# A change to a kernel

A Trainium2 kernel in Tile. Each change is traced through the code before it is run; then its result is given, and at the end why.

## The inputs

The reference program's inputs, by name, type and shape:

~~~text
x: float32 [3125, 256]
src: int32 [53125]
dst: int32 [53125]
edge_attr_3: float32 [53125, 3]
edge_type_8: int32 [53125]
L0_gnn_Wl1: float32 [256, 256]
L0_gnn_Wr1: float32 [256, 256]
L0_gnn_att1: float32 [4, 64]
L0_gnn_b1: float32 [256]
L0_gnn_Wl2: float32 [256, 256]
L0_gnn_Wr2: float32 [256, 256]
L0_gnn_att2: float32 [1, 256]
L0_gnn_b2: float32 [256]
L0_ffn_W_fx: float32 [256, 512]
L0_ffn_b_fx: float32 [512]
L0_ffn_W_x: float32 [256, 512]
L0_ffn_b_x: float32 [512]
L0_ffn_W_slice: float32 [64, 64]
L0_ffn_b_slice: float32 [64]
L0_ffn_W_q: float32 [64, 64]
L0_ffn_W_k: float32 [64, 64]
L0_ffn_W_v: float32 [64, 64]
L0_ffn_W_out: float32 [512, 256]
L0_ffn_b_out: float32 [256]
L0_ffn_temperature: float32 [1, 8, 1, 1]
L1_gnn_weight: float32 [8, 256, 256]
L1_gnn_h_bias: float32 [256]
L1_gnn_loop_weight: float32 [256, 256]
L1_ffn_W_gat: float32 [256, 16]
L1_ffn_att_src: float32 [4, 4]
L1_ffn_att_dst: float32 [4, 4]
L1_ffn_b_gat: float32 [16]
L1_ffn_ln_gamma: float32 [16]
L1_ffn_ln_beta: float32 [16]
L1_ffn_W1: float32 [4, 256, 512]
L1_ffn_b1: float32 [4, 512]
L1_ffn_W2: float32 [4, 512, 256]
L1_ffn_b2: float32 [4, 256]
L1_ffn_edge_index: int32 [2, 65536]
L2_gnn_W1: float32 [256, 256]
L2_gnn_b1: float32 [256]
L2_gnn_W2: float32 [256, 256]
L2_gnn_b2: float32 [256]
L2_ffn_router_w: float32 [32, 256]
L2_ffn_router_b: float32 [32]
L2_ffn_W1: float32 [32, 256, 64]
L2_ffn_b1: float32 [32, 64]
L2_ffn_W2: float32 [32, 64, 256]
L2_ffn_b2: float32 [32, 256]
L3_gnn_W: float32 [256, 256]
L3_gnn_a_src: float32 [8, 32]
L3_gnn_a_dst: float32 [8, 32]
L3_gnn_edge_W: float32 [256, 3]
L3_gnn_edge_b: float32 [256]
L3_gnn_bias: float32 [256]
L3_ffn_Wg: float32 [256, 8]
L3_ffn_bg: float32 [8]
L3_ffn_W1: float32 [8, 256, 1024]
L3_ffn_b1: float32 [8, 1024]
L3_ffn_W2: float32 [8, 1024, 256]
L3_ffn_b2: float32 [8, 256]
~~~

## The kernel

This version passes the check below. Parts that the changes do not touch are left out, as marked.

~~~python
import itertools
import math
from contextlib import ExitStack
from types import SimpleNamespace
import concourse.bass as bass
import concourse.tile as tile
from concourse import mybir
from concourse._compat import with_exitstack
from concourse.masks import make_identity
F32 = mybir.dt.float32
BF16 = mybir.dt.bfloat16
I32 = mybir.dt.int32
AF = mybir.ActivationFunctionType
ALU = mybir.AluOpType
AX = mybir.AxisListType
PSUM = bass.MemoryType.PSUM
DRAM = bass.MemoryType.DRAM
P = 128
D = 256
KD = D // P
N = 3125
NT = (N + P - 1) // P
NP = NT * P
LAST = N - (NT - 1) * P
BIG = 1.0e30
# ... lines 26 to 33 left out
def parts(tc, a, k, X, XNT):
    nc = tc.nc
    dram, ident, ident_b, lane, ones = k.dram, k.ident, k.ident_b, k.lane, k.ones
# ... lines 37 to 88 left out
    def edge_places(name, keep, sp, sw, pp, src, dst, parts, extra):
        n_edges = dst.shape[0]
        J = n_edges // parts
        T = n_edge_tiles(n_edges)
        words = 8 if extra else 2
        TW = -(-T // WG) * WG
# ... lines 95 to 109 left out
        past = sp.tile([parts, J], F32, name="past")
        nc.vector.tensor_scalar(past, d_i, float(N), None, op0=ALU.is_ge)
        nc.vector.scalar_tensor_tensor(w_f, past, 1000.0, w_f, op0=ALU.mult, op1=ALU.add)
# ... lines 113 to 121 left out
        before = sp.tile([P, P], F32, name="before")
# ... lines 123 to 140 left out
        nc.vector.tensor_scalar(pos, w_f, float(NT), DROPPED, op0=ALU.is_ge, op1=ALU.mult)
# ... lines 142 to 211 left out
    def gather(pool, table, width, idx, name="g"):
        g = pool.tile([P, width], F32, name=name)
        gather.last = nc.gpsimd.indirect_dma_start(out=g, out_offset=None, in_=table,
                                                  in_offset=bass.IndirectOffsetOnAxis(ap=idx, axis=0))
        return g
# ... lines 217 to 222 left out
    def softmax_edges(T, rec, win, table, width, H, C1, dst_feat, dst_w, logits, M, O, psum,
# ... lines 224 to 226 left out
        with tc.tile_pool(name="eg", bufs=LAG * STEPS + 2) as eg, \
                tc.tile_pool(name="ew", bufs=LAG * STEPS) as ew:
# ... lines 229 to 231 left out
            def steps(t):
# ... lines 233 to 239 left out
                pen = ew.tile([P, P], BF16, name="pen")
# ... lines 241 to 255 left out
                pb = psum.tile([P, H, P], F32, name="pb", bufs=2 if nb == 1 else 1)
# ... lines 257 to 286 left out
                if H == 1:
                    last = nc.vector.scalar_tensor_tensor(ob, ob, ex[:, 1:2], ag, op0=ALU.mult, op1=ALU.add)
# ... lines 289 to 297 left out
    def sum_edges(T, rec, win, table, idx_word, acc, width, count=False):
# ... lines 299 to 357 left out
    def moe(E, F, gates, w1, b1, w2, b2):
        FC = F // P
        with tc.tile_pool(name="mw", bufs=2) as mw, tc.tile_pool(name="mc", bufs=1) as mc:
# ... lines 361 to 364 left out
            gt = rows_t(mc, gates, E, "gt")
# ... lines 366 to 391 left out
    def gatv2(wl, wr, att, H, rec, win, T, O):
        C = D // H
        table = dram.tile([NP, H * (C + 1)], F32, name=f"gat{H}")
        with tc.tile_pool(name="gp", bufs=1) as gp:
# ... lines 396 to 406 left out
            with tc.tile_pool(name="gw", bufs=2) as gw, tc.tile_pool(name="gps", bufs=2, space=PSUM) as gps:
# ... lines 408 to 456 left out
    def layer_slices():
        H, C, INNER = 8, 64, 512
        PR = H // 2
        with tc.tile_pool(name="sc", bufs=1) as sc, tc.tile_pool(name="sk", bufs=2) as sk:
# ... lines 461 to 530 left out
            with tc.tile_pool(name="atp", bufs=1, space=PSUM) as atp:
                for c in range(PR):
# ... lines 533 to 542 left out
                    for w, nm in ((wq, "qt"), (wk, "kt")):
                        ps = atp.tile([P, P], F32, name="a_ps", bufs=2)
                        nc.tensor.matmul(ps, w, tbt, start=True, stop=True)
                        s_ = sk.tile([P, P], F32, name=nm)
# ... lines 547 to 592 left out
    def layer_rgcn(rec, win, T, deg):
        R = 8
        layernorm()
        table = dram.tile([R * NP, D], F32, name="rel")
        with tc.tile_pool(name="rc", bufs=1) as rc, tc.tile_pool(name="rw", bufs=2) as rw:
# ... lines 598 to 603 left out
            acc = rc.tile([P, NT, D + 1], F32, name="acc")
# ... lines 605 to 654 left out
    def layer_gat_moe(rec, win, T):
        H, C = 4, 4
        HC = H * C
        WID = H * (C + 1) + H
        layernorm()
        table = dram.tile([NP, WID], F32, name="gmoe")
        with tc.tile_pool(name="gc", bufs=1) as gc:
# ... lines 662 to 697 left out
    def layer_gcn(rec, win, T, deg):
        with tc.tile_pool(name="nc_", bufs=1) as cp, tc.tile_pool(name="ncw", bufs=2) as cw:
# ... lines 700 to 702 left out
            acc = cp.tile([P, NT, D], F32, name="acc")
            def conv(i):
                table = dram.tile([NP, D], F32, name=f"gcn{i}")
# ... lines 706 to 718 left out
            for t in range(NT):
                nc.vector.scalar_tensor_tensor(h[:, t, :], acc[:, t, :], dinv[:, t : t + 1], b1,
                                               op0=ALU.mult, op1=ALU.add)
                sq = cw.tile([P, D], F32, name="sq")
# ... lines 723 to 729 left out
            for t in range(NT):
# ... lines 731 to 733 left out
                nc.vector.tensor_add(X[:, t, :], X[:, t, :], acc[:, t, :])
    def layer_switch():
        E, H = 32, 64
        PR = E // 2
        with tc.tile_pool(name="wc", bufs=1) as wc:
# ... lines 739 to 752 left out
            with tc.tile_pool(name="wr", bufs=1) as wr:
                lg = wr.tile([P, NT, E], F32, name="lgs")
                with tc.tile_pool(name="wrp", bufs=2, space=PSUM) as wrp:
                    for t in range(NT):
                        ps = wrp.tile([P, E], F32, name="lg_ps")
                        node_matmul(ps, t, rw, slice(0, E))
# ... lines 759 to 762 left out
            pen = wc.tile([E, NP], F32, name="pens")
            nc.vector.tensor_scalar(pen, pt, -1.0, BIG, op0=ALU.add, op1=ALU.mult)
            with tc.tile_pool(name="wps", bufs=3, space=PSUM) as wps, tc.tile_pool(name="wh", bufs=2) as wh:
                for c, n in CHUNKS:
                    ht = wh.tile([P, PR, 512], F32, name="hts")
                    for q in range(PR):
# ... lines 769 to 772 left out
                        nc.tensor.matmul(ps[:, :n], sel[:, 2 * q : 2 * q + 2, :].rearrange("e s h -> e (s h)"),
                                         pen[:, c : c + n], start=False, stop=True)
# ... lines 775 to 783 left out
    def layer_gat_attr(rec, win, T):
        H, C = 8, 32
        WID = H * (C + 1) + H
        layernorm()
        table = dram.tile([NP, WID], F32, name="gattr")
        with tc.tile_pool(name="ac", bufs=1) as ac:
# ... lines 790 to 800 left out
            nc.vector.memset(M, -BIG)
            with tc.tile_pool(name="aw", bufs=3) as aw, tc.tile_pool(name="aps", bufs=2, space=PSUM) as aps:
                for t in range(NT):
                    ps = aps.tile([P, D], F32, name="h_ps")
                    node_matmul(ps, t, w, slice(0, D))
# ... lines 806 to 815 left out
                    nc.sync.dma_start(table[t * P : (t + 1) * P, :], tb)
            with tc.tile_pool(name="ape", bufs=1, space=PSUM) as ape:
# ... lines 818 to 833 left out
                softmax_edges(T, rec, win, table, WID, H, C + 1, HD, D + H, logits, M, O, ape)
# ... lines 835 to 843 left out
    def layer_moe():
        E = 8
        with tc.tile_pool(name="fc", bufs=1) as fc:
# ... lines 847 to 849 left out
            with tc.tile_pool(name="fps", bufs=2, space=PSUM) as fps:
                for t in range(NT):
                    ps = fps.tile([P, E], F32, name="lg_ps")
                    node_matmul(ps, t, wg, slice(0, E))
# ... lines 854 to 857 left out
def general(tc, a, out, k):
    nc = tc.nc
    with tc.tile_pool(name="gconst", bufs=1) as const:
        X = const.tile([P, NT, D], F32, name="X")
        XNT = const.tile([P, KD, NP], F32, name="XNT")
# ... lines 863 to 866 left out
        def main_extra(sp, rec, rec_i, s_i, J):
# ... lines 868 to 870 left out
            nc.vector.scalar_tensor_tensor(ty, ty, float(NP), s_i, op0=ALU.mult, op1=ALU.add)
# ... lines 872 to 892 left out
E = 53125
# ... lines 894 to 896 left out
C4 = 4
def profile():
# ... lines 899 to 901 left out
        p.append(p[-1] * mean / i)
    ks = []
    for g in range(NT):
        d = 1
        while True:
            tail = max(1.0 - sum(p[:d]), 0.0)
            c = N * tail
            if (c < 1e-3) if g == 0 else (c + 4.0 * math.sqrt(c * (1.0 - tail)) <= P * g):
                break
            d += 1
        ks.append(d)
    return ks
KS = profile()
# ... lines 915 to 920 stand in the diff
R1W = 568
R1S = R1W + 16
RC = 16
RSUB = 144
R2W = 520
KR = [n - 1 for n in KS]
OFFR = [sum(KR[:g]) for g in range(NT)]
TOTR = sum(KR)
W4 = D + 4
W1 = D + 1
RR = 2 * W4 + D
def index(ap):
    return bass.IndirectOffsetOnAxis(ap=ap, axis=0)
def gather(nc, out_, table, idx):
    return nc.gpsimd.indirect_dma_start(out=out_, out_offset=None, in_=table, in_offset=index(idx))
def scatter(tc, group, table, idx, in_, **bounds):
    s = tc.nc.gpsimd.indirect_dma_start(out=table, out_offset=index(idx), in_=in_, in_offset=None, **bounds)
    tc.declare_no_dep(s.ins, group=group, reason="each node has a row of its own")
    tc.add_to_no_dep_group(group, s.ins)
def pipeline(tc, seq, bufs, lead, fetch, steps, tail, beside=None, pace=2):
    at = SimpleNamespace(fetched=0, step=0, live=0, tails=[])
    n = len(seq)
    def turn():
        for _ in range(2):
            if at.fetched < n and at.live < bufs and at.fetched <= at.step + lead:
                fetch(*seq[at.fetched])
                at.fetched += 1
                at.live += 1
        ended = None
        if at.step < at.fetched or at.fetched == n:
            for j, step in enumerate(steps):
                i = at.step - j
                if 0 <= i < n:
                    done = step(*seq[i])
                    if j == len(steps) - 1:
                        at.live -= done or 0
# ... lines 957 to 959 left out
        for t in list(at.tails):
            done = next(t, None)
            if done is None:
                at.tails.remove(t)
            else:
                at.live -= done
        if ended:
            at.tails.append(ended)
        if beside:
            for _ in range(pace):
                next(beside, None)
    with tc.manual_schedule():
        while at.fetched < n:
            turn()
    while at.step < n + len(steps) - 1 or at.tails:
# ... lines 975 to 997 left out
def by_degree(tc, k, pool, psum, name, cls, total, slots, record, table, bad):
    nc = tc.nc
    R, M = cls.shape[0], cls.shape[1]
    cls_f = pool.tile([P, DC], F32, name="cls_f")
    nc.gpsimd.iota(cls_f, pattern=[[1, DC]], base=0, channel_multiplier=0, allow_small_or_imprecise_dtypes=True)
    before = pool.tile([P, P], F32, name="before")
# ... lines 1004 to 1026 left out
    nc.vector.tensor_scalar_add(bb, bb, float(total - 1))
# ... lines 1028 to 1043 left out
    for g in range(NT - 1, -1, -1):
        nc.gpsimd.memset(least[:, slots[g] + 1 : slots[g] + 2], float(total - P * g))
# ... lines 1046 to 1049 left out
    for t in range(M):
        scatter(tc, name, table, rank_i[:, t : t + 1], nrec[:, t, :])
        for _ in range(4):
            yield 0
def route_keys(tc, a, k, pool, bad):
    nc = tc.nc
    k.keys_d = k.dram.tile([P, RJ + P], I32, name="keys_d")
    k.route_n = k.dram.tile([P, 1], F32, name="route_n")
# ... lines 1058 to 1067 left out
    nc.vector.tensor_scalar(here, d_i, float(N), None, op0=ALU.is_lt)
# ... lines 1069 to 1071 left out
    nc.vector.tensor_scalar(bad, n, float(R1W - RQ - 1), None, op0=ALU.is_gt)
# ... lines 1073 to 1094 left out
def prologue(tc, a, k):
    nc, dram, ident, ones = tc.nc, k.dram, k.ident, k.ones
    f = parts(tc, a, k, None, None)
    k.rec_d = dram.tile([E + 48, RW], F32, name="rec_d")
    k.perm_d = dram.tile([NP, 4], F32, name="perm_d")
    k.T1 = dram.tile([NP, W4], F32, name="T1")
    k.R1 = dram.tile([NP, RR], F32, name="R1")
    with tc.tile_pool(name="pr", bufs=1) as pr, tc.tile_pool(name="prw", bufs=3) as prw, \
            tc.tile_pool(name="prp", bufs=1, space=PSUM) as prp, \
# ... lines 1104 to 1108 left out
        X = pr.tile([P, NT, D], F32, name="X0")
# ... lines 1110 to 1150 left out
        nc.vector.tensor_scalar(real, n_f, float(N), None, op0=ALU.is_lt)
# ... lines 1152 to 1159 left out
        for _ in by_degree(tc, k, pr, lambda n: prp.tile([P, P], F32, name="s_ps", bufs=2)[:, :n], "perm", cls,
# ... lines 1161 to 1216 left out
def quick(ctx: ExitStack, tc: tile.TileContext, a: dict, out: bass.AP, k):
    nc, dram, ident, ones = tc.nc, k.dram, k.ident, k.ones
    q = ctx.enter_context(tc.tile_pool(name="q", bufs=1))
    X = q.tile([P, NT, D], F32, name="X")
# ... lines 1221 to 1226 left out
    recs_i = recs.bitcast(I32)
    pen = q.tile([P, TOT], F32, name="pen")
    relz = q.tile([P, TOT], I32, name="relz")
    live = q.tile([P, TOT], F32, name="live")
# ... lines 1231 to 1238 left out
    def table_of(name, width, rows=NP + 1):
        t = dram.tile([rows, width], F32, name=name)
        nc.sync.dma_start(t[NP : NP + 1, :], zero[:, :width])
        return t
# ... lines 1243 to 1249 left out
    def norm_pieces(pool, psum, gs, into=None, then=()):
# ... lines 1251 to 1253 left out
        var, s_, r = (pool.tile([P, n], F32, name="ln_" + k_) for k_ in ("var", "s", "r"))
# ... lines 1255 to 1276 left out
    def normed(pool, psum, gs, into=None):
        for _ in norm_pieces(pool, psum, gs, into):
            pass
    def token_tables(name, choices, n_exp, rows):
        T = (choices * NP + n_exp * (rows - 1)) // rows
        tin, tout = (dram.tile([T * rows, D], F32, name=f"{name}_{s}") for s in ("in", "out"))
# ... lines 1283 to 1295 left out
    def expert_places(pool, psum, ohs, n_exp, rows, T, pos_i):
# ... lines 1297 to 1304 left out
        before = pool.tile([P, P], F32, name="pl_before")
# ... lines 1306 to 1316 left out
        nc.vector.tensor_scalar_add(n_i, cps[:, 0, :], float(rows - 1))
# ... lines 1318 to 1324 left out
        nc.vector.tensor_scalar(base, base, float(rows), -1.0, op0=ALU.mult, op1=ALU.add)
# ... lines 1326 to 1331 left out
        TW = -(-T // WG) * WG
# ... lines 1333 to 1335 left out
        past = pool.tile([1, TW, n_exp], F32, name="pl_past")
        nc.vector.tensor_tensor(past, tile_no[:, :, None].to_broadcast([1, TW, n_exp]),
                                ends[0:1, None, :].to_broadcast([1, TW, n_exp]), ALU.is_ge)
        win_f = pool.tile([1, TW], F32, name="pl_winf")
        nc.vector.tensor_reduce(win_f, past, AX.X, ALU.add)
        win = pool.tile([1, TW], I32, name="pl_win")
        nc.vector.tensor_scalar_min(win, win_f, float(n_exp - 1))
# ... lines 1343 to 1347 left out
    def in_turns(T, steps, beside=None, pace=None):
        with tc.manual_schedule():
            for s in range(T + max(d for _, d in steps)):
# ... lines 1351 to 1353 left out
                if beside:
                    for _ in range(pace(s)):
                        next(beside, None)
            if beside:
                for _ in beside:
                    pass
    def chunks(g, own=0):
        n = KS[g] + own
        return [(c, min(C4, n - c)) for c in range(0, n, C4)]
    def all_chunks(own=0):
        return [(g, c, n, c + n == KS[g] + own) for g in range(NT) for c, n in chunks(g, own)]
    def weigh(pool, psum, g, L, H, tiles, own=0):
        K = KS[g] + own
        by_head = L.rearrange("p k h -> p h k")
        nc.vector.tensor_add(L[:, : KS[g], :], L[:, : KS[g], :],
                             pen[:, OFF[g] : OFF[g] + KS[g], None].to_broadcast([P, KS[g], H]))
        mx = pool.tile([P, H], F32, name="mx")
        nc.vector.tensor_reduce(mx, by_head, AX.X, ALU.max)
        if not own:
            nc.vector.tensor_scalar_max(mx, mx, -0.5 * BIG)
# ... lines 1374 to 1378 left out
        acc = psum.tile([P, D], F32, name="acc", bufs=2)
        held = []
        def summed():
            for c, n, wv in held:
                for s in range(n):
                    nc.tensor.matmul(acc, ident, wv[:, s, :], start=(c + s == 0), stop=(c + s == K - 1))
            held.clear()
        todo = list(zip(chunks(g, own), tiles))
        per = 2 if len(todo) > 6 else 1
        for i in range(0, len(todo), per):
            made = []
            for (c, n), t in todo[i : i + per]:
                wv = pool.tile([P, C4, D], F32, name="wv", bufs=4)
# ... lines 1392 to 1403 left out
        weighed[g] = acc, den
        yield 0
    weighed = {}
    def gat(H, table, own_rows, att, gp, mp, sp, psum, opened, finish, beside=None):
        W = D + H
        st = {}
        def fetch(g, c, n, last):
# ... lines 1411 to 1414 left out
            t = st[g].tiles[c] = gp.tile([P, C4, W], F32, name="gt")
            for s in range(n - last):
                gather(nc, t[:, s, :], table, recs_i[:, OFF[g] + c + s, 0:1])
        def own(g, c, n, last):
            if c == 0:
                opened(g)
                st[g].L = sp.tile([P, KS[g] + 1, H], F32, name="L", bufs=4)
            if last:
                nc.scalar.copy(st[g].tiles[c][:, n - 1, :], st[g].R[:, 0, :])
        def add(g, c, n, last):
            m = st[g].m = mp.tile([P, C4, W], F32, name="m")
            nc.vector.tensor_add(m[:, :n, :], st[g].tiles[c][:, :n, :], st[g].R[:, 1:2, :].to_broadcast([P, n, W]))
            nc.scalar.activation(m[:, :n, :D], m[:, :n, :D], AF.Abs)
            ms[g, c] = m
# ... lines 1429 to 1434 left out
        def tail(g):
            yield from weigh(sp, psum, g, st[g].L, H, list(st[g].tiles.values()), own=1)
            st.pop(g)
            yield from finish(g, *weighed.pop(g))
        pipeline(tc, all_chunks(1), gbufs, 8, fetch, (own, add, score), tail, beside)
    def plain_sum(table, idx, gp, psum, start, tail, beside=None):
        accs, tiles = {}, {}
        def fetch(g, c, n, last):
            t = tiles[g, c] = gp.tile([P, C4, D], F32, name="gt")
            for s in range(n):
                gather(nc, t[:, s, :], table, idx[:, OFF[g] + c + s : OFF[g] + c + s + 1])
        def add(g, c, n, last):
            if c == 0:
                accs[g] = psum.tile([P, D], F32, name="acc", bufs=2)
                start(accs[g], g)
            t = tiles.pop((g, c))
            for s in range(n):
# ... lines 1452 to 1460 stand in the diff
            at = -(-at // P) * P
# ... lines 1462 to 1480 stand in the diff
        nc.vector.scalar_tensor_tensor(t, t, -1.0, firsts[:, :, 0], op0=ALU.mult, op1=ALU.mult)
        nc.vector.tensor_scalar(t, t, j_f, None, op0=ALU.add)
    def edge_places(pool):
        src = pool.tile([P, TOT], I32, name="ep_s")
        nc.vector.tensor_copy(src, recs_i[:, :, 0])
        part = pool.tile([P, TOT], I32, name="ep_p")
        pb = pool.tile([P, 2, TOT], F32, name="ep_pb")
        nc.vector.tensor_single_scalar(part, src, P - 1, op=ALU.bitwise_and)
        nc.vector.tensor_copy(pb[:, 0, :], part)
        nc.vector.tensor_single_scalar(src, src, 7, op=ALU.logical_shift_right)
# ... lines 1491 to 1498 stand in the diff
        W = wp.tile([P, TB, 2, P], F32, name="em_w")
        nc.vector.memset(W, 512.0)
        for g, (w, n, at) in enumerate(TILES):
            e = w * KS[g]
            full, rest = P // w, P % w * KS[g]
            rows = slots_of(g).rearrange("(s m) -> s m", s=2)
            r = at % P
            nc.sync.dma_start(W[r : r + full, at // P, :, :e],
                              rows[:, : full * e].rearrange("s (i e) -> i s e", e=e))
            if rest:
                nc.sync.dma_start(W[r + full : r + n, at // P, :, :rest],
                                  rows[:, full * e :].rearrange("s (i e) -> i s e", i=1))
        columns = wp.tile([P, 256], BF16, name="em_c")
        nc.gpsimd.iota(columns, pattern=[[1, 256]], base=0, channel_multiplier=0,
                       allow_small_or_imprecise_dtypes=True)
        cols = wp.tile([P, TB, 2, P], BF16, name="em_cols")
# ... lines 1515 to 1521 left out
    def one_hots(pool, cols, columns, g):
        w, n, at = TILES[g]
        e, z = w * KS[g], w * NT
        part = pool.tile([e, n, P], BF16, name="em_p")
        block = pool.tile([e, n, z], BF16, name="em_b")
        m = slice(at % P, at % P + n)
        for t, s, c in ((part, 0, P), (block, 1, z)):
            nc.vector.tensor_tensor(t, columns[:e, None, :c].to_broadcast([e, n, c]),
                                    cols[:e, at // P, s, m][:, :, None].to_broadcast([e, n, c]), ALU.is_equal)
        return part, block
    def edge_blocks(psum, g, part, block, A):
        w, n, _ = TILES[g]
        z = w * NT
        for i in range(0, n, 2):
            ps = psum.tile([P, 2, 256], F32, name="em_ps", bufs=3)
            m = min(2, n - i)
            for j in range(m):
                nc.tensor.matmul(ps[:, j, :z], part[:, i + j, :], block[:, i + j, :], start=True, stop=True)
# ... lines 1540 to 1548 left out
    sorted1 = dram.tile([P, R1S], F32, name="sorted1")
    pieces_d = dram.tile([RQ, 2, P], I32, name="pieces_d")
    csr_d = dram.tile([RQ * R2W + 48, 1], I32, name="csr_d")
    perm2_d = dram.tile([NP, 4], F32, name="perm2_d")
# ... lines 1553 to 1580 left out
    def route_pieces(pool):
        pieces = pool.tile([RQ, 2, P], I32, name="rp_at")
        nc.sync.dma_start(pieces, pieces_d)
        G = pool.tile([RQ, P, RC], F32, name="rp_g")
        for i in range(P):
            gather(nc, G[:, i, :], sorted1.rearrange("p (j o) -> (p j) o", o=1), pieces[:, 0, i : i + 1])
        return pieces, G
    def route_merge(pool, psum, pieces, G):
# ... lines 1589 to 1599 left out
        nc.gpsimd.memset(lim[:, 0:1], float(RC))
        nc.gpsimd.memset(lim[:, 1:5], float(RSUB))
        nc.gpsimd.memset(lim[:, 5:6], float(R2W - 26))
# ... lines 1603 to 1652 left out
        for i in range(4):
            part = G[:, i * P // 4 : (i + 1) * P // 4, :].rearrange("q p c -> q (p c)")
            yield from in_order(nc, part, whole[:, i * RSUB : (i + 1) * RSUB], RSUB // 8)
# ... lines 1656 to 1660 left out
        nc.vector.tensor_scalar(at_f, at[:, :26], 0.0, float(R2W - 1), op0=ALU.max, op1=ALU.min)
# ... lines 1662 to 1675 left out
        pads = pool.tile([NP - N, 4], F32, name="rm_pads")
# ... lines 1677 to 1694 left out
    with tc.tile_pool(name="gg", bufs=gbufs) as gp, tc.tile_pool(name="gm", bufs=3) as mp, \
            tc.tile_pool(name="gs", bufs=3) as sp, tc.tile_pool(name="gw", bufs=1) as wp, \
# ... lines 1697 to 1707 left out
        def own_rows1(g):
            o, K = OFF[g], KS[g]
            gather(nc, recs[:, o : o + K, :].rearrange("p k w -> p (k w)"), k.rec_d, PRi[:, g, 1:2])
            R = sp.tile([P, RR], F32, name="R", bufs=5)
# ... lines 1712 to 1750 left out
        def own_rows2(g):
            R = sp.tile([P, 2, W1], F32, name="R", bufs=5)
# ... lines 1753 to 1763 left out
        for _ in lists:
            pass
    with tc.tile_pool(name="rt", bufs=1) as rt_pool:
# ... lines 1767 to 1773 left out
        with tc.tile_pool(name="sc", bufs=1) as sc:
# ... lines 1775 to 1795 left out
            with tc.tile_pool(name="tkp", bufs=1, space=PSUM) as tkp, tc.tile_pool(name="sk", bufs=2) as sk:
# ... lines 1797 to 1896 left out
            with tc.tile_pool(name="sop", bufs=2, space=PSUM) as sop, tc.tile_pool(name="sk", bufs=2) as sk:
# ... lines 1898 to 1930 left out
        GW = 32
# ... lines 1932 to 1934 left out
        with tc.tile_pool(name="rg", bufs=12) as gp, tc.tile_pool(name="rs", bufs=2) as sp, \
                tc.tile_pool(name="rc", bufs=1) as wp, tc.tile_pool(name="rcp", bufs=1, space=PSUM) as psum:
# ... lines 1937 to 1943 left out
            def loop(acc, g):
                for c in range(KD):
                    nc.tensor.matmul(acc, XNT[:, c, g * P : (g + 1) * P], wl[:, c, :], start=(c == 0), stop=False)
            def tail(g, acc):
                nc.vector.scalar_tensor_tensor(X[:, g, :], acc, 0.5 ** 0.5, X[:, g, :], op0=ALU.mult, op1=ALU.add)
                nc.vector.tensor_add(X[:, g, :], X[:, g, :], hb)
                if g % BATCH < BATCH - 1:
                    return
                yield 0
                gs = range(g - BATCH + 1, g + 1)
                yield from norm_pieces(sp, psum, gs)
                tbs = []
                for g_ in gs:
                    ps = psum.tile([P, HC], F32, name="hg_ps", bufs=2)
                    f.node_matmul(ps, g_, wg, slice(0, HC))
                    tb = sp.tile([P, GW], F32, name="tb", bufs=2 * BATCH)
# ... lines 1960 to 1974 left out
            merge = route_merge(wp, lambda n: psum.tile([P, P], F32, name="m_ps")[:, :n], pieces, G)
            plain_sum(rel, relz, gp, psum, loop, tail, merge)
            for _ in merge:
                pass
    gd = dram.tile([NP, C], F32, name="gd")
    def gate_rows(gc):
        return {n: f.row(a["L1_ffn_" + n], HC, gc, n) for n in ("b_gat", "ln_gamma", "ln_beta")}
    def gates_by_slots(gc, gp, sp, beside, pieces):
# ... lines 1983 to 1988 left out
        own, tiles, Ls, gates = {}, {}, {}, {}
        at = gc.tile([P, NT], I32, name="own_at")
        hg = gc.tile([P, BATCH, HC], F32, name="hg")
        tmp = gc.tile([P, BATCH, HC], F32, name="tmp")
        iota_c = gc.tile([P, BATCH, C], F32, name="iota_c")
        nc.gpsimd.iota(iota_c, pattern=[[0, BATCH], [1, C]], base=0, channel_multiplier=0,
                       allow_small_or_imprecise_dtypes=True)
        out_ = gc.tile([P, NT, C], F32, name="gates_o")
        def begin(g):
            o, K = OFFR[g], KR[g]
            gather(nc, recs2[:, o : o + K], csr_d, PR2i[:, g, 1:2])
            own[g] = sp.tile([P, GW], F32, name="own", bufs=4)
            gather(nc, own[g], gm, PR2i[:, g, 0:1])
        def fetch(g):
            t = tiles[g] = gp.tile([P, KR[g] + 1, GW], F32, name="gt")
            for i in range(KR[g]):
                gather(nc, t[:, i, :], gm, recs2[:, OFFR[g] + i : OFFR[g] + i + 1])
            nc.scalar.copy(t[:, KR[g], :], own[g])
        def score(g):
            K, t = KR[g], tiles[g]
            nc.vector.tensor_copy(at[:, g : g + 1], own[g].bitcast(I32)[:, H * (C + 3) : H * (C + 3) + 1])
            L = Ls[g] = sp.tile([P, K + 1, H], F32, name="L")
            pen2 = sp.tile([P, K], F32, name="pen2")
            nc.vector.tensor_scalar(pen2, slot[:, :K], PR2[:, g, 2:3], -BIG, op0=ALU.is_ge, op1=ALU.mult)
            nc.vector.tensor_add(L, t[:, :, H * (C + 1) : H * (C + 2)],
                                 own[g][:, None, H * (C + 2) : H * (C + 3)].to_broadcast([P, K + 1, H]))
# ... lines 2015 to 2020 left out
        def add(g):
            K, t, L = KR[g], tiles.pop(g), Ls.pop(g)
            tv = t[:, :, : H * (C + 1)].rearrange("p k (h c) -> p k h c", h=H)
            nc.vector.tensor_mul(tv, tv, L[:, :, :, None].to_broadcast([P, K + 1, H, C + 1]))
            nc.vector.tensor_reduce(O[:, g, :, :].rearrange("p h c -> p (h c)"),
                                    t[:, :, : H * (C + 1)].rearrange("p k c -> p c k"), AX.X, ALU.add)
        def send(g):
            scatter(tc, "gd", gd, at[:, g : g + 1], out_[:, g, :])
        def close(g):
            if g % BATCH == BATCH - 1:
                b = slice(g - BATCH + 1, g + 1)
                nc.vector.tensor_copy(out_[:, b, :], f.gat_gates(gc, O[:, b, :, :], hg, tmp, rows, iota_c))
        def send_earlier(g):
            if g < NT - 2 * BATCH:
                send(g)
        done = [-(-pieces * sum(KR[:s_ + 1]) * 21 // (20 * TOTR)) for s_ in range(NT)]
        in_turns(NT, ((begin, 0), (fetch, 1), (score, 2), (add, 3), (close, 4), (send_earlier, 9)), beside,
                 lambda s_: done[min(s_, NT - 1)] - (done[min(s_, NT) - 1] if s_ else 0))
        for g in range(NT - 2 * BATCH, NT):
            send(g)
    def gates_by_tiles(gc):
# ... lines 2042 to 2062 left out
        gn = dram.tile([NP, C], F32, name="gn")
        nc.sync.dma_start(gn.rearrange("(t p) w -> p t w", p=P), gates_n)
        gates = gc.tile([P, NT, C], F32, name="gates_o")
        for g in range(NT):
            gather(nc, gates[:, g, :], gn, pid(g))
        nc.sync.dma_start(gd.rearrange("(p t) w -> p t w", p=P), gates)
    each_d = dram.tile([4, NP, D], F32, name="each_d")
    def beside_gates(pool, wp, psum):
        EX, F = 4, 512
        FC = F // P
        b1_sb = wp.tile([P, EX, FC], F32, name="x_b1")
# ... lines 2074 to 2109 left out
                nc.vector.tensor_add(y[:, i : i + z, :], ps[:, :z, :],
                                     ws[units[u][0]][2][:, None, :].to_broadcast([P, z, D]))
        def store(u):
            e, c0, n = units[u]
            nc.sync.dma_start(each_d[e, c0 : c0 + n, :].rearrange("(i p) d -> p i d", p=P), ys.pop(u)[:, : n // P, :])
        load(0)
        cols, columns, turn = edge_columns(wp, psum)
        clear = itertools.chain(cleared(sw_in), cleared(top_in))
        U = len(units)
        for i in range(U + 3):
            if i % len(CHUNKS) == 2 and i // len(CHUNKS) + 1 < EX:
                load(i // len(CHUNKS) + 1)
            if 0 <= i - 2 < U:
# ... lines 2123 to 2133 stand in the diff
            if 0 <= i - 1 < U:
                work.append(back(i - 1))
            for _ in itertools.chain(*work):
                next(products, None)
            for _ in products:
# ... lines 2139 to 2145 stand in the diff
        for _ in clear:
            pass
    v = nc.values_load(k.flag2[0:1, 0:1], min_val=0, max_val=1)
    with tc.If(v == 0) as c2:
        with tc.tile_pool(name="gc", bufs=1) as gc, tc.tile_pool(name="gq", bufs=4) as gp, \
                tc.tile_pool(name="gr", bufs=2) as sp, tc.tile_pool(name="gx", bufs=2) as xp, \
                tc.tile_pool(name="gxp", bufs=1, space=PSUM) as psum:
            gates_by_slots(gc, gp, sp, beside_gates(xp, gc, psum), 4 * len(CHUNKS) + 3)
    with c2.Else():
        with tc.tile_pool(name="gc", bufs=1) as gc:
            gates_by_tiles(gc)
        with tc.tile_pool(name="gc", bufs=1) as gc, tc.tile_pool(name="gx", bufs=2) as xp, \
                tc.tile_pool(name="gxp", bufs=1, space=PSUM) as psum:
            for _ in beside_gates(xp, gc, psum):
                pass
    with tc.tile_pool(name="ge", bufs=1) as gc, tc.tile_pool(name="gy", bufs=4) as gp:
        gates = gc.tile([P, NT, C], F32, name="gates")
        nc.sync.dma_start(gates, gd.rearrange("(p t) w -> p t w", p=P))
        for g in range(NT):
            y = gp.tile([P, 4, D], F32, name="y")
# ... lines 2166 to 2174 left out
    rs = dram.tile([SWE, SWH + 1, D + 1], F32, name="rs")
    nc.sync.dma_start(rs[:, :SWH, :D], a["L2_ffn_W2"])
    nc.sync.dma_start(rs[:, SWH, :D], a["L2_ffn_b2"])
    nc.sync.dma_start(rs[:, :SWH, D], a["L2_ffn_b1"])
    nc.sync.dma_start(rs[:, SWH, D], zero[0:1, :SWE])
    with tc.tile_pool(name="ng", bufs=3) as gp, tc.tile_pool(name="ns", bufs=3) as sp, \
            tc.tile_pool(name="nw", bufs=1) as wp, tc.tile_pool(name="nps", bufs=1, space=PSUM) as psum:
        rw = f.kxn(a["L2_ffn_router_w"], SWE, wp, "rws")
        rb = f.row(a["L2_ffn_router_b"], SWE, wp, "rbs")
        own = wp.tile([P, NT, D], F32, name="own")
        ws = [f.kxn(a[f"L2_gnn_W{i}"], D, wp, f"w{i}") for i in (1, 2)]
        b1 = f.row(a["L2_gnn_b1"], D, wp, "b1")
        b2 = f.row(a["L2_gnn_b2"], D, wp, "b2")
# ... lines 2188 to 2194 stand in the diff
            for gs in batches():
                b = slice(gs[0], gs[-1] + 1)
                F = sp.tile([P, BATCH, D], F32, name="F", bufs=2)
                nc.sync.dma_start(F, table[gs[0] * P : (gs[-1] + 1) * P, :].rearrange("(t p) d -> p t d", p=P))
# ... lines 2199 to 2206 stand in the diff
                for b in range(NT):
                    nc.tensor.matmul(acc.rearrange("p s d -> p (s d)"), A[:, b, :],
                                     F12[:, b, :, :].rearrange("p s d -> p (s d)"),
# ... lines 2210 to 2221 stand in the diff
            for t in tails:
                for _ in t:
                    pass
        def to_table(i, g, cols):
            ps = psum.tile([P, D], F32, name="c_ps", bufs=2)
            for c in range(KD):
                nc.tensor.matmul(ps, cols[:, c, :], ws[i][:, c, :], start=(c == 0), stop=(c == KD - 1))
            nc.scalar.activation(own[:, g, :], ps, AF.Copy, scale=dinv[:, g : g + 1])
        for gs in batches():
            normed(sp, psum, gs, XN)
            for g in gs:
                to_table(0, g, XNT[:, :, g * P : (g + 1) * P])
                scatter(tc, "gcn0", tables[0], pid(g), own[:, g, :])
        def tail1(g, acc):
            i = g % BATCH
            if i == 0:
# ... lines 2238 to 2244 stand in the diff
            if i < BATCH - 1:
                return
            hs, gs = st.hs, range(g - BATCH + 1, g + 1)
            r = f.root(sp, st.ss, [P, BATCH], 1e-12, "nrm")
            yield 0
            for i, g_ in enumerate(gs):
                nc.vector.tensor_scalar(hs[i], hs[i], r[:, i : i + 1], None, op0=ALU.mult)
                ht = sp.tile([P, KD, P], F32, name="ht")
                to_columns(sp, psum, hs[i], ht)
                yield 0
                to_table(1, g_, ht)
            for _ in range(3):
                yield 0
            for g_ in gs:
                scatter(tc, "gcn1", tables[1], pid(g_), own[:, g_, :])
                yield 0
        st = SimpleNamespace()
        edge_sum(tables[0], tail1)
        def tail2(g, acc):
            nc.vector.tensor_add(X[:, g, :], X[:, g, :], b2)
            nc.vector.tensor_add(X[:, g, :], X[:, g, :], XN[:, g, :])
            nc.vector.scalar_tensor_tensor(X[:, g, :], acc, dinv[:, g : g + 1], X[:, g, :],
                                           op0=ALU.mult, op1=ALU.add)
            if g % BATCH == BATCH - 1:
                gs = range(g - BATCH + 1, g + 1)
# ... lines 2270 to 2282 left out
        edge_sum(tables[1], tail2)
    with tc.tile_pool(name="wc", bufs=1) as wc, tc.tile_pool(name="ww", bufs=6) as ww, \
# ... lines 2285 to 2337 left out
    TA = dram.tile([NP, WA], F32, name="TA")
    lg3 = xnp.tile([P, NT, E3], F32, name="lg3")
    b1t = dram.tile([E3, P, FC3], F32, name="b1t")
# ... lines 2341 to 2344 left out
    with tc.tile_pool(name="ag", bufs=abufs) as gp, tc.tile_pool(name="am", bufs=2) as mp, \
            tc.tile_pool(name="as", bufs=2) as sp, tc.tile_pool(name="aw", bufs=1) as wp, \
            tc.tile_pool(name="aps", bufs=1, space=PSUM) as psum:
        w = wp.tile([P, KD, D + 2 * H], F32, name="w3")
        nc.sync.dma_start(w[:, :, :D], a["L3_gnn_W"].rearrange("(k p) n -> p k n", p=P))
        bias = f.row(a["L3_gnn_bias"], D, wp, "bias3")
        wg = f.kxn(a["L3_ffn_Wg"], E3, wp, "wg3")
        bg = f.row(a["L3_ffn_bg"], E3, wp, "bg3")
        for i, n in enumerate(("a_src", "a_dst")):
            r = f.row(a["L3_gnn_" + n], D, wp, "a_row")
            t = mp.tile([P, C4, D], F32, name="m")[:, :KD, :]
# ... lines 2356 to 2358 left out
        EW = wp.tile([4 * SE, SE, D], F32, name="EW")
# ... lines 2360 to 2367 left out
        turns = SimpleNamespace(tile=lambda *_, **__: tps2[:, next(halves), :, :])
        for gs in batches():
            y = [gp.tile([P, C4, WA], F32, name="gt") for _ in range(2)]
            for i, g in enumerate(gs):
                yi = y[i // C4][:, i % C4, :D]
                gather(nc, yi, sw_out, sw_pos[:, g : g + 1])
                nc.vector.tensor_add(X[:, g, :], X[:, g, :], yi)
            normed(sp, turns, gs)
            for g in gs:
                ps = psum.tile([P, 2, D], F32, name="e_ps", bufs=4).rearrange("p s d -> p (s d)")[:, : D + 2 * H]
                f.node_matmul(ps, g, w, slice(0, D + 2 * H))
# ... lines 2379 to 2384 left out
        def fetch(g, c, n, last):
            t = gp.tile([P, C4, WA], F32, name="gt")
            tiles.setdefault(g, []).append(t)
            for s in range(n):
                gather(nc, t[:, s, :], TA, recs_i[:, OFF[g] + c + s, 0:1])
        def attrs(g, c, n, last):
            if c % SE == 0:
                cn = min(SE, KS[g] - c)
                o = OFF[g] + c
                attr = atts[g, c] = sp.tile([P, SE, 4], F32, name="attr")
                nc.scalar.copy(attr[:, :cn, :], recs[:, o : o + cn, 2:6])
        def attrs_turned(g, c, n, last):
            if c % SE == 0:
                cn = min(SE, KS[g] - c)
# ... lines 2399 to 2401 left out
        def attrs_copied(g, c, n, last):
            if c % SE == 0:
                cn = min(SE, KS[g] - c)
                att = sp.tile([P, P], F32, name="att", bufs=3)
                nc.scalar.copy(att[: 4 * cn, :], atts[g, c][: 4 * cn, :])
                for c_ in range(c, c + cn, C4):
# ... lines 2408 to 2417 left out
        def score(g, c, n, last):
            if c == 0:
                Ls[g] = sp.tile([P, KS[g], H], F32, name="L", bufs=4)
            m, L = mp.tile([P, C4, D], F32, name="m"), Ls[g][:, c : c + n, :]
# ... lines 2422 to 2433 left out
        def tail(g):
# ... lines 2435 to 2438 left out
            acc, den = weighed.pop(g)
# ... lines 2440 to 2449 left out
        ready = (attrs_copied, attrs_turned, attrs)
# ... lines 2451 to 2461 left out
    with tc.tile_pool(name="fc", bufs=1) as fc, tc.tile_pool(name="fw", bufs=2) as fw, \
# ... lines 2463 to 2517 left out
        def given_back3(j):
            _, _, _, w2, b2 = ld.pop(j)
# ... lines 2520 to 2540 left out
    k = SimpleNamespace(dram=ctx.enter_context(tc.tile_pool(name="dram", bufs=1, space=DRAM)))
# ... lines 2542 to 2588 left out
~~~

## The check

Each version is built for the chip and then run in the instruction-level simulator with its race detector on. The run must end, and the outputs must be finite and agree with the reference within bounds. A version can fail by a data race, a semaphore race, a deadlock, NaN or inf, wrong values, a read of memory that it has not written, or a refusal by the build. The simulator fills memory that was never written with NaN and refuses most reads of bytes that still belong to an earlier tile. Tile gives a tile its slot at its first write; tiles of one tag take their slots in the order in which the code first writes them, while other ready work may be reordered; a deadlock over slots is found when the kernel is built.

## Change 1, to the kernel above

~~~diff
--- before.py
+++ after.py
@@ -915,6 +915,7 @@
 OFF = [sum(KS[:g]) for g in range(NT)]
 TOT = sum(KS)
 DC = KS[0] + 3
+GD = 17
 BATCH = 5
 RJ = 512
 RQ = N // 25
@@ -1452,9 +1453,9 @@
                 nc.tensor.matmul(accs[g], ident, t[:, s, :], start=False, stop=(last and s == n - 1))
             return 1
         pipeline(tc, all_chunks(), 12, 8, fetch, (add,), lambda g: tail(g, accs.pop(g)), beside, 4)
-    adj = dram.tile([NT, P, NT * P], BF16, name="adj")
+    adj = dram.tile([GD, P, NT * P], BF16, name="adj")
     TILES, at = [], 0
-    for g in range(NT):
+    for g in range(GD):
         w = min(10, P // KS[g])
         n = -(-P // w)
         if at % P + n > P:
@@ -1462,19 +1463,19 @@
         TILES.append((w, n, at))
         at += n
     TB = -(-at // P)
-    slots_d = dram.tile([2 * P * TOT], F32, name="slots_d")
+    slots_d = dram.tile([2 * P * OFF[GD]], F32, name="slots_d")
     def slots_of(g):
-        return slots_d[2 * P * OFF[g] : 2 * P * OFF[g + 1] if g + 1 < NT else 2 * P * TOT]
-    t_at = q.tile([P, NT], F32, name="t_at")
+        return slots_d[2 * P * OFF[g] : 2 * P * OFF[g + 1]]
+    t_at = q.tile([P, GD], F32, name="t_at")
     with tc.tile_pool(name="ep", bufs=1) as pool:
         NJ = max(n for _, n, _ in TILES)
-        firsts = pool.tile([P, NT, NJ], F32, name="ep_first")
+        firsts = pool.tile([P, GD, NJ], F32, name="ep_first")
         for g, (w, _, _) in enumerate(TILES):
             nc.gpsimd.iota(firsts[:, g, :], pattern=[[w, NJ]], base=w, channel_multiplier=0,
                            allow_small_or_imprecise_dtypes=True)
         j_f = pool.tile([P, 1], F32, name="ep_j")
         nc.gpsimd.iota(j_f, pattern=[[0, 1]], base=0, channel_multiplier=1, allow_small_or_imprecise_dtypes=True)
-        past = pool.tile([P, NT, NJ], F32, name="ep_past")
+        past = pool.tile([P, GD, NJ], F32, name="ep_past")
         nc.vector.tensor_scalar(past, firsts, j_f, None, op0=ALU.is_le)
         t = t_at
         nc.vector.tensor_reduce(t, past, AX.X, ALU.add)
@@ -1491,8 +1492,9 @@
         for g, (w, _, _) in enumerate(TILES):
             o = slice(OFF[g], OFF[g] + KS[g])
             nc.vector.tensor_scalar(pb[:, 1, o], src[:, o], float(w), t_at[:, g : g + 1], op0=ALU.mult, op1=ALU.add)
-        nc.vector.scalar_tensor_tensor(pb[:, 1, :], pen, -512.0 / BIG, pb[:, 1, :], op0=ALU.mult, op1=ALU.add)
-        for g in range(NT):
+        m = slice(0, OFF[GD])
+        nc.vector.scalar_tensor_tensor(pb[:, 1, m], pen[:, m], -512.0 / BIG, pb[:, 1, m], op0=ALU.mult, op1=ALU.add)
+        for g in range(GD):
             o = slice(OFF[g], OFF[g] + KS[g])
             nc.sync.dma_start(slots_of(g).rearrange("(s p k) -> p s k", s=2, p=P), pb[:, :, o])
     def edge_columns(wp, psum):
@@ -2123,11 +2125,11 @@
                 biased(i - 2)
             if i == 2:
                 turn()
-            if 3 <= i < NT + 3:
+            if 3 <= i < GD + 3:
                 hots[i - 3] = one_hots(pool, cols, columns, i - 3)
             g = i - 4
             products = iter(())
-            if 0 <= g < NT:
+            if 0 <= g < GD:
                 As[g] = pool.tile([P, NT, P], BF16, name="em_a")
                 products = edge_blocks(psum, g, *hots.pop(g), As[g])
             work = [hidden(i)] if i < U else []
@@ -2139,7 +2141,7 @@
                 pass
             if 0 <= i - 3 < U:
                 store(i - 3)
-            if 0 <= g - 1 < NT:
+            if 0 <= g - 1 < GD:
                 nc.sync.dma_start(adj[g - 1], As.pop(g - 1).rearrange("p b j -> p (b j)"))
             next(clear, None)
             yield 0
@@ -2188,7 +2190,13 @@
         deg = wp.tile([P, NT], F32, name="deg")
         nc.vector.tensor_scalar_add(deg, PR[:, :, 2], 1.0)
         dinv = f.root(wp, deg, [P, NT], 1e-6, "dinv")
-        tables = [dram.tile([NP, D], F32, name=f"gcn{i}") for i in (1, 2)]
+        tables = [table_of(f"gcn{i}", D) for i in (1, 2)]
+        o = OFF[GD]
+        z = wp.tile([P, TOT - o], F32, name="z_f")
+        nc.vector.tensor_scalar(z, recs_i[:, o:, 0], float(-NP), None, op0=ALU.add)
+        nc.vector.tensor_mul(z, z, live[:, o:])
+        zi = wp.tile([P, TOT - o], I32, name="z_i")
+        nc.vector.tensor_scalar(zi, z, float(NP), None, op0=ALU.add)
         F12 = XNT.rearrange("p k n -> p (k n)").bitcast(BF16).rearrange("p (b s d) -> p b s d", s=2, d=D)
         F3_ = wp.tile([P, NT, D], BF16, name="F3")
         def edge_sum(table, tail):
@@ -2199,8 +2207,21 @@
                 for i in range(2):
                     nc.scalar.copy(F12[:, b, i, :], F)
                     nc.vector.tensor_sub(F if i == 0 else F3_[:, b, :], F, F12[:, b, i, :])
-            tails = []
-            for g in range(NT):
+            tails, ready = [], set()
+            def gathered():
+                for g in [*range(NT - BATCH, NT), *range(GD, NT - BATCH)]:
+                    for c, n in chunks(g):
+                        t = gp.tile([P, C4, D], F32, name="gt", bufs=3)
+                        for i in range(n):
+                            k_ = OFF[g] - OFF[GD] + c + i
+                            gather(nc, t[:, i, :], table, zi[:, k_ : k_ + 1])
+                        part = sp.tile([P, D], F32, name="g_part", bufs=2)
+                        nc.vector.tensor_reduce(part, t[:, :n, :].rearrange("p s d -> p d s"), AX.X, ALU.add)
+                        nc.vector.tensor_add(own[:, g, :], own[:, g, :], part)
+                        if c + n == KS[g]:
+                            ready.add(g)
+                        yield 0
+            def products(g):
                 A = gp.tile([P, NT, P], BF16, name="adj_g")
                 nc.sync.dma_start(A.rearrange("p b j -> p (b j)"), adj[g])
                 acc = psum.tile([P, 2, D], F32, name="acc", bufs=2)
@@ -2210,12 +2231,23 @@
                                      start=(b == 0), stop=False, skip_group_check=True)
                     nc.tensor.matmul(acc[:, 0, :], A[:, b, :], F3_[:, b, :], start=False, stop=(b == NT - 1),
                                      skip_group_check=True)
+                return acc
+            beside = gathered()
+            for g in [*range(2 * BATCH), *range(NT - BATCH, NT), *range(2 * BATCH, NT - BATCH)]:
+                if g < GD:
+                    acc = products(g)
+                    for _ in range(2):
+                        next(beside, None)
+                while g >= GD and g not in ready:
+                    next(beside)
                 for t in list(tails):
                     if next(t, None) is None:
                         tails.remove(t)
-                s_ = sp.tile([P, D], F32, name="sum")
-                nc.vector.tensor_add(s_, acc[:, 0, :], own[:, g, :])
-                nc.vector.tensor_add(s_, s_, acc[:, 1, :])
+                s_ = own[:, g, :]
+                if g < GD:
+                    s_ = sp.tile([P, D], F32, name="sum", bufs=2)
+                    nc.vector.tensor_add(s_, acc[:, 0, :], own[:, g, :])
+                    nc.vector.tensor_add(s_, s_, acc[:, 1, :])
                 t = tail(g, s_)
                 if t:
                     tails.append(t)
@@ -2238,7 +2270,7 @@
                 st.hs, st.ss = [], sp.tile([P, BATCH], F32, name="ss")
             h = sp.tile([P, D], F32, name="h", bufs=2 * BATCH)
             nc.vector.scalar_tensor_tensor(h, acc, dinv[:, g : g + 1], b1, op0=ALU.mult, op1=ALU.add)
-            sq = sp.tile([P, D], F32, name="sq")
+            sq = sp.tile([P, D], F32, name="sq", bufs=2)
             nc.vector.tensor_mul(sq, h, h)
             nc.vector.tensor_reduce(st.ss[:, i : i + 1], sq, AX.X, ALU.add)
             st.hs.append(h)
~~~

### Trace

1. The diff, hunk by hunk.
- `GD = 17`: new constant.
- `adj` shrinks to `[GD, P, NT * P]`; `TILES` gets 17 entries, which sets `TB`.
- `slots_d` shrinks to `2 * P * OFF[GD]`; `t_at`, `firsts`, `past` get 17 columns.
- `edge_places`: penalty and DMAs cover slots `0..OFF[GD]`.
- `beside_gates`: `one_hots`, `edge_blocks` and the `adj` store run for g < 17.
- `tables` come from `table_of` (NP + 1 rows); new tiles `z_f`, `z_i` read `recs_i`, `live`.
- `edge_sum`: generator `gathered` (tags `gt` bufs 3, `g_part` bufs 2) adds into `own`; `products` uses tags `adj_g`, PSUM `acc`.
- New group order; `s_` aliases `own[:, g, :]` for g ≥ 17; tag `sum` to bufs 2.
- Tag `sq` to bufs 2.

2. Numbers. NT = ceil(3125/128) = 25, NP = 3200, BATCH = 5. E/N = 53125/3125 = 17; the definition of `mean` is left out. With mean 17, a hand run of `profile` gives for g = 17 the bound 2176: tail 0.72 (d = 15) gives c = 2250, too large; tail 0.63 (d = 16) gives 1965 + 4·27 = 2073, so KS[17] ≈ 16. For g = 24, bound 3072: d = 10 gives 3043 + 36 = 3079, d = 11 gives 2972 + 48 = 3020, so KS[24] ≈ 11. Groups 17 to 24 have 3 or 4 chunks each.

3. Index tables. Does `slots_of` stay inside `slots_d`? g = 16 ends at `2 * P * OFF[17]`, exactly the new size. `pb[:, 1, o]` is written only for the 17 `TILES` entries, and both the penalty (slice `m`) and the DMA `pb[:, :, o]` read only slots below `OFF[GD]`. The unwritten tail of `pb[:, 1, :]` has no printed reader. `edge_columns` iterates `TILES`, and `W` is memset whole before its DMAs.

4. `beside_gates`. The call passes `4 * len(CHUNKS) + 3` pieces; with chunks of 512 over 3200, that is 7 chunks, U = 28 and i = 0..30. `one_hots` runs at i = 3..19, `edge_blocks` at i = 4..20 and pops `hots[g]` made one trip earlier, and the store at i = 5..21 writes `adj[0..16]`. `products(g)` is called only under `if g < GD`, so every `adj[g]` read has its writer.

5. The index `zi`. z = (src − 3200)·live, zi = z + 3200: a live slot yields src, a dead slot yields 3200. Row 3200 exists because `table_of` has `rows=NP + 1` and writes `t[NP : NP + 1, :]` from `zero[:, :width]`. All values are integers below 2^24; the Trainium skill, "VectorE: DVE Perf Modes", states that integer operands are converted to fp32 and are exact in that range. A dead slot holding a large pattern in `recs_i` still converts to a finite number, and times 0 gives 0. The inputs of `tensor_mul` are both SBUF tiles starting at partition 0. The writer of `live` is left out; `relz` and `plain_sum` are printed, but whether `relz` uses `live` is not.

6. Do source ids address the table rows? The products path splits `recs_i[:, :, 0]` into `src & 127` and `src >> 7`, and `F` loads table row t·128 + p as block t, partition p. Row number equals src in both paths, so the gather picks the same rows that A selects. `k_ = OFF[g] - OFF[17] + c + i` runs from 0 (g = 17) to TOT − o − 1 (last slot of g = 24), inside `zi`.

7. Does the extra row disturb other accesses? `F` reads `table[gs[0]*P : (gs[-1]+1)*P]`, at most row 3199. The scatters `pid(g)` are unchanged, and the gather's `in_=table` covers 3201 rows: 3200 from the scatters, which the `F` loads already read in full, plus the zero row. The gathers are not in the no-dep groups `gcn0`, `gcn1`, so Tile orders them after the scatters. The Trainium skill, "DMA: Bandwidth & Descriptors", warns that a shared queue does not order two DMAs; the order here comes from the tracked dependency on the table tile.

8. Group order: 0..9, 20..24, 10..19. Every batch stays contiguous, so `i == 0` opens `st.hs`, `st.ss` and `i == 4` closes them. For g = 0..9 the generator advances 20 chunks, covering groups 20..24 (about 3 to 4 chunks each, 15 to 20). Any shortfall is made up by `while g not in ready`. For g = 10..16 it advances 14 more through 17, 18, 19; `next(beside, None)` tolerates exhaustion. The bare `next(beside)` runs only while g is not ready, and `ready.add(g)` comes before the `yield`, so no StopIteration. Group 19 is last in both orders, so all chunks are issued.

9. The hazard on `own`: a tail of pass 1 overwrites `own[:, g_]` through `to_table(1, g_, ht)`. Can this precede an add into the same rows? The tail of batch 20..24 starts after `tail(24)`, when 20..24 are all ready. Batch 15..19 starts after `tail(19)`. `tail1` reads `acc` at once into `h` in the printed statement, but `tail1` contains `yield`, so its body runs only at the first `next`. That happens on the following trip, or in the final drain for g = 19.

10. Following that delay. `s_` of group g is read on trip g + 1, in the `tails` loop, before the next `sum` tile is written; two slots suffice, and one would. Tails with i < 4 return at once and are removed. For an aliased `s_ = own[:, g]`, the read on the next trip precedes the overwrite: for g = 24 the same generator reads `acc` first, then yields. On trip 10, `tail1(24)` binds `hs = st.hs`, and `tail1(10)` rebinds `st` only on trip 11; `r` is computed from `st.ss` before the first yield. The gap from 9 to 20 behaves alike.

11. Slots of `h` (10). A closing tail has 1 + 5 + 3 + 5 yields, one per trip. Batch 0..4: first `next` on trip 5, `hs[0]` consumed on trips 6 and 7, `hs[4]` on 10 and 11. The eleventh `h` is written on trip 11 in the slot of h0, freed on trip 6 or 7. The reordering keeps five trips per batch, so the counts hold for every batch. `sq` is written and reduced at once. `gt` is released by its reduce and `g_part` by its add, both traced before the next tile of the tag. No slot cycle appears.

12. Pass 1 scatters into `tables[1]` while gathers read `tables[0]`: different tiles. The final drain traces all `gcn1` scatters before `edge_sum(tables[1], tail2)`, whose adds into `own[:, g]` are a tracked write after the scatter's read of `own`. Without that order the table would hold summed rows; Tile draws it since only scatter pairs share the group. `tail2` reads `acc` and `XN` per group; its batch part is left out.

13. PSUM `acc` has bufs 2 and is consumed in the same trip by the two adds into `sum`. For g ≥ 17 the stale `acc` variable is not read. No new PSUM tile.

14. SBUF per partition. Added: `gt` 3·4096 = 12288, `g_part` 2·1024 = 2048, `z_f` and `z_i` about 110·4·2 ≈ 900 bytes. Freed: `sum` 1024, `sq` 1024, `t_at` 32. Net about 13 KiB. Printed residents include X, XNT, own at 25600 each, F3 12800, `adj_g` 19200, F 10240, h 10240; `XN`, `recs` and others are left out, so the total cannot be formed. The trimming of `sum` and `sq` suggests that space is tight.

15. Operands: `tensor_reduce` over the view `p d s` keeps partitions in dim 0 with step 256 inside the row, and only `:n` written slots are read. Gathers are issued from GpSimd, SBUF destination.

16. Weighing. No printed line yields a certain fault. The riskiest new access is the gather through `zi`, closed by `table_of`'s zero row and `tensor_mul(z, z, live[:, o:])`, provided `live` is 0 or 1. Residual risks, in order: no SBUF space at build, then `live` or pool lifetimes in lines left out. The forecast is a pass.

Verdict before the run: it passes the check (chance of passing: 72 in 100).

### Result

The version passed the check. It also gave the right result on a Trainium2 chip.

## Why change 1 passed

A near version read memory that it had not written, or went out of bounds:

~~~text
RuntimeError: Attempt to read data for sbuf tensor ep_pb_10598 (id: 1392) accessed memory that's potentially conflicting with
  - L_1826 (line 1422, id: 276)
  - L_2523 (line 1422, id: 374)
  - L_3214 (line 1422, 
~~~

From that version to this one:

~~~diff
--- before.py
+++ after.py
@@ -1493,5 +1493,6 @@
             o = slice(OFF[g], OFF[g] + KS[g])
             nc.vector.tensor_scalar(pb[:, 1, o], src[:, o], float(w), t_at[:, g : g + 1], op0=ALU.mult, op1=ALU.add)
-        nc.vector.scalar_tensor_tensor(pb[:, 1, :], pen, -512.0 / BIG, pb[:, 1, :], op0=ALU.mult, op1=ALU.add)
+        m = slice(0, OFF[GD])
+        nc.vector.scalar_tensor_tensor(pb[:, 1, m], pen[:, m], -512.0 / BIG, pb[:, 1, m], op0=ALU.mult, op1=ALU.add)
         for g in range(GD):
             o = slice(OFF[g], OFF[g] + KS[g])
~~~

The weak place is `pb` in `edge_places`. Before the penalty, its plane 1 is written only by the loop `for g, (w, _, _) in enumerate(TILES)`, through `pb[:, 1, o]`. Once `TILES` is built from `range(GD)`, that loop covers slots 0 to `OFF[GD]` and leaves the slots of the 8 groups 17 to 24 unwritten. Plane 0 is still filled whole by `tensor_copy(pb[:, 0, :], part)`.

The near version kept the in-place penalty on `pb[:, 1, :]`, which reads that unwritten tail. The message names `ep_pb_10598` and lists earlier `L` tiles as owners of those bytes. It does not print the reading instruction, but the penalty is the only line that differs. The deciding rule is the check's, shown in the message: most reads of bytes that still belong to an earlier tile are refused, this one included.

`m = slice(0, OFF[GD])` keeps the read inside the written range. The DMAs after it read `pb[:, :, o]` only for g in `range(GD)`. In the original kernel the full-width penalty was safe because `TILES` had all NT entries.

In the near version the tail feeds no printed reader, so the stale values would likely not reach an output on a chip (not run).

The trace in hindsight. Step 3 decided it: `pb[:, 1, o]` is written for 17 entries, and the penalty and the DMA stay below `OFF[GD]`.

Step 11 is false in timing: "first `next` on trip 5, `hs[0]` consumed on trips 6 and 7, `hs[4]` on 10 and 11". One `yield` stands inside the `hs` loop and runs once per tile, after `to_columns` has read `hs[i]`, so `hs[0]` is consumed on trip 6 and `hs[4]` on trip 10. The slot conclusion stands. Step 10 is false in its trip numbers when trips are counted as in step 11: in the order 0..9, 20..24, 10..19, `tail1(24)` first runs on trip 15 and `tail1(10)` on trip 16 (the trips of groups 10 and 11), and `s_` is read on the next trip, which is trip g + 1 only up to g = 9. Its conclusion stands.

Steps 2, 4, 5 and 12 rested on left-out lines or a guess (`mean`, `CHUNKS`, `live`, the batch part of `tail2`). The pass settles step 14's SBUF doubt and, for these inputs, `live`.

To carry over. When a change shortens a loop that fills a tile slice by slice, check every later access to that tile with a full `:` range, in-place updates included, against the range that is still written.
